# Reordering of the per-chunk split-precision steps (keys, state, attention, projections) on the scalar and vector engines in the attention loop

A Trainium2 kernel in raw Bass, reviewed for correctness before it was run.

## The reference

~~~python
import numpy as np
import jax
import jax.numpy as jnp
def _softmax(x, axis=-1):
    return jax.nn.softmax(x, axis=axis)
def _gelu(x):
    return jax.nn.gelu(x, approximate=True)
def _silu(x):
    return jax.nn.silu(x)
def _sigmoid(x):
    return jax.nn.sigmoid(x)
def _layernorm(x, axis=-1, eps=1e-05):
    m = jnp.mean(x, axis=axis, keepdims=True)
    v = jnp.var(x, axis=axis, keepdims=True)
    return (x - m) / jnp.sqrt(v + eps)
def _scatter_add(tgt, idx, src, axis=0):
    return tgt.at[idx].add(src)
def _segment_sum(src, seg, n):
    return jax.ops.segment_sum(src, seg, n)
kernel_name = 'mk_seq_preln_d1_jaxref_r4_a655c6'
def setup_inputs(seed: int=0):
    np.random.seed(seed)
    _w = jnp.asarray
    def _L0_attn_setup():
        import jax, jax.numpy as jnp
        import numpy as np
        DIM = 512
        HEAD_DIM = 128
        NH = DIM // HEAD_DIM
        CHUNK = 128
        def _forward(x, Wq, bq, Wk, bk, Wv, bv, Wbeta, bbeta, Walpha, balpha):
            B, T, D = x.shape
            H, S, C = (NH, HEAD_DIM, CHUNK)
            q = (x @ Wq + bq).reshape(B, T, H, S)
            k = (x @ Wk + bk).reshape(B, T, H, S)
            v = (x @ Wv + bv).reshape(B, T, H, S)
            k = k / jnp.maximum(jnp.linalg.norm(k, axis=-1, keepdims=True), 1e-12)
            alpha_val = jax.nn.sigmoid(x @ Walpha + balpha).reshape(B, T, H, 1)
            beta = jax.nn.softplus(x @ Wbeta + bbeta).reshape(B, T, H, 1)
            pad = -T % C
            def padt(t):
                return jnp.pad(t, ((0, 0), (0, pad), (0, 0), (0, 0))) if pad else t
            qp, kp, vp = (padt(q), padt(k), padt(v))
            ap, bp = (padt(alpha_val), padt(beta))
            Tp = T + pad
            n = Tp // C
            def ch(t):
                return t.reshape(B, n, C, H, t.shape[-1]).transpose(0, 1, 3, 2, 4)
            qc, kc, vc, bc = (ch(qp), ch(kp), ch(vp), ch(bp))
            cla = jnp.cumsum(jnp.log(ch(ap) + 1e-06), axis=3)
            decay = jnp.exp(cla - jnp.swapaxes(cla, -1, -2))
            causal = jnp.tril(jnp.ones((C, C), dtype=bool))
            decay = jnp.where(causal, decay, 0.0)
            attn = jnp.einsum('bnhcd,bnhed->bnhce', qc, kc) * jnp.swapaxes(bc, -1, -2) * decay
            y_local = jnp.einsum('bnhce,bnhed->bnhcd', attn, vc)
            chunk_decay = jnp.exp(cla)
            cla_end = cla[:, :, :, -1:, :]
            total_decay = jnp.exp(cla_end)
            decay_to_end = jnp.exp(cla_end - cla)
            kw = kc * bc * decay_to_end
            delta = jnp.einsum('bnhcd,bnhce->bnhde', vc, kw)
            state0 = jnp.zeros((B, H, S, S), x.dtype)
            def step(state, inp):
                q_i, yloc_i, cd_i, td_i, d_i = inp
                y_glob = jnp.einsum('bhce,bhde->bhcd', q_i, state) * cd_i
                new_state = state * td_i + d_i
                return (new_state, y_glob + yloc_i)
            xs = (jnp.moveaxis(qc, 1, 0), jnp.moveaxis(y_local, 1, 0), jnp.moveaxis(chunk_decay, 1, 0), jnp.moveaxis(total_decay, 1, 0), jnp.moveaxis(delta, 1, 0))
            final_state, y_chunks = jax.lax.scan(step, state0, xs)
            y = jnp.moveaxis(y_chunks, 0, 1)
            y = y.transpose(0, 1, 3, 2, 4).reshape(B, Tp, D)[:, :T, :]
            surprise = jnp.linalg.norm(y_local, axis=-1).mean(axis=-1)
            surprise = surprise.reshape(B, -1, 1).mean(axis=1, keepdims=True)
            return (y, final_state, surprise, alpha_val)
        def _reference_tuple_inner(x, Wq, bq, Wk, bk, Wv, bv, Wbeta, bbeta, Walpha, balpha):
            return _forward(x, Wq, bq, Wk, bk, Wv, bv, Wbeta, bbeta, Walpha, balpha)
        key = jax.random.key(seed)
        ks = jax.random.split(key, 6)
        B, T = (2, 1024)
        s = 1.0 / np.sqrt(DIM)
        def lin(k, out_dim):
            k1, k2 = jax.random.split(k)
            W = jax.random.uniform(k1, (DIM, out_dim), minval=-s, maxval=s, dtype=jnp.float32)
            b = jax.random.uniform(k2, (out_dim,), minval=-s, maxval=s, dtype=jnp.float32)
            return (W, b)
        Wq, bq = lin(ks[0], NH * HEAD_DIM)
        Wk, bk = lin(ks[1], NH * HEAD_DIM)
        Wv, bv = lin(ks[2], NH * HEAD_DIM)
        Wbeta, bbeta = lin(ks[3], NH)
        Walpha, _ = lin(ks[4], NH)
        balpha = jnp.full((NH,), 2.0, dtype=jnp.float32)
        x = jax.random.normal(ks[5], (B, T, DIM), dtype=jnp.float32)
        return {'x': x, 'Wq': Wq, 'bq': bq, 'Wk': Wk, 'bk': bk, 'Wv': Wv, 'bv': bv, 'Wbeta': Wbeta, 'bbeta': bbeta, 'Walpha': Walpha, 'balpha': balpha}
    _L0_attn_in = _L0_attn_setup()
    def _L0_ffn_setup():
        import jax, jax.numpy as jnp
        import numpy as np
        BLOCK_SIZE = 32
        HIDDEN_SIZE = 512
        MLP_DIM = 4096
        NVFP4_LUT = jnp.array([0.0, 0.5, 1.0, 1.5, 2.0, 3.0, 4.0, 6.0, 0.0, -0.5, -1.0, -1.5, -2.0, -3.0, -4.0, -6.0], dtype=jnp.float32)
        def dequant_nvfp4(W_packed, scales, block=BLOCK_SIZE):
            N = W_packed.shape[0]
            low = W_packed & 15
            high = W_packed >> 4 & 15
            idx = jnp.stack([low, high], axis=-1).reshape(N, -1)
            vals = NVFP4_LUT[idx]
            K = vals.shape[1]
            vals = vals.reshape(N, K // block, block) * scales[:, :, None]
            return vals.reshape(N, K)
        key = jax.random.key(seed)
        ks = jax.random.split(key, 7)
        x = jax.random.normal(ks[0], (4, 32, HIDDEN_SIZE), dtype=jnp.float32)
        gate_W_packed = jax.random.randint(ks[1], (MLP_DIM, HIDDEN_SIZE // 2), 0, 64, dtype=jnp.int32)
        gate_scales = jax.random.uniform(ks[2], (MLP_DIM, HIDDEN_SIZE // BLOCK_SIZE), dtype=jnp.float32) * 0.1 + 0.001
        up_W_packed = jax.random.randint(ks[3], (MLP_DIM, HIDDEN_SIZE // 2), 0, 64, dtype=jnp.int32)
        up_scales = jax.random.uniform(ks[4], (MLP_DIM, HIDDEN_SIZE // BLOCK_SIZE), dtype=jnp.float32) * 0.1 + 0.001
        down_W_packed = jax.random.randint(ks[5], (HIDDEN_SIZE, MLP_DIM // 2), 0, 64, dtype=jnp.int32)
        down_scales = jax.random.uniform(ks[6], (HIDDEN_SIZE, MLP_DIM // BLOCK_SIZE), dtype=jnp.float32) * 0.1 + 0.001
        return {'x': x, 'gate_W_packed': gate_W_packed, 'gate_scales': gate_scales, 'up_W_packed': up_W_packed, 'up_scales': up_scales, 'down_W_packed': down_W_packed, 'down_scales': down_scales}
    _L0_ffn_in = _L0_ffn_setup()
    _d = {'L0_attn_x': _L0_attn_in['x'], 'L0_attn_Wq': _L0_attn_in['Wq'], 'L0_attn_bq': _L0_attn_in['bq'], 'L0_attn_Wk': _L0_attn_in['Wk'], 'L0_attn_bk': _L0_attn_in['bk'], 'L0_attn_Wv': _L0_attn_in['Wv'], 'L0_attn_bv': _L0_attn_in['bv'], 'L0_attn_Wbeta': _L0_attn_in['Wbeta'], 'L0_attn_bbeta': _L0_attn_in['bbeta'], 'L0_attn_Walpha': _L0_attn_in['Walpha'], 'L0_attn_balpha': _L0_attn_in['balpha'], 'L0_ffn_gate_W_packed': _L0_ffn_in['gate_W_packed'], 'L0_ffn_gate_scales': _L0_ffn_in['gate_scales'], 'L0_ffn_up_W_packed': _L0_ffn_in['up_W_packed'], 'L0_ffn_up_scales': _L0_ffn_in['up_scales'], 'L0_ffn_down_W_packed': _L0_ffn_in['down_W_packed'], 'L0_ffn_down_scales': _L0_ffn_in['down_scales']}
    _x0 = _d['L0_attn_x']
    _d['L0_attn_x'] = jax.random.normal(jax.random.fold_in(jax.random.key(seed), 1), (4, 512, 512), dtype=_x0.dtype)
    del _x0
    return _d
def reference(L0_attn_x, L0_attn_Wq, L0_attn_bq, L0_attn_Wk, L0_attn_bk, L0_attn_Wv, L0_attn_bv, L0_attn_Wbeta, L0_attn_bbeta, L0_attn_Walpha, L0_attn_balpha, L0_ffn_gate_W_packed, L0_ffn_gate_scales, L0_ffn_up_W_packed, L0_ffn_up_scales, L0_ffn_down_W_packed, L0_ffn_down_scales):
    def _L0_attn_ref(x, Wq, bq, Wk, bk, Wv, bv, Wbeta, bbeta, Walpha, balpha):
        import jax, jax.numpy as jnp
        import numpy as np
        DIM = 512
        HEAD_DIM = 128
        NH = DIM // HEAD_DIM
        CHUNK = 128
        def _forward(x, Wq, bq, Wk, bk, Wv, bv, Wbeta, bbeta, Walpha, balpha):
            B, T, D = x.shape
            H, S, C = (NH, HEAD_DIM, CHUNK)
            q = (x @ Wq + bq).reshape(B, T, H, S)
            k = (x @ Wk + bk).reshape(B, T, H, S)
            v = (x @ Wv + bv).reshape(B, T, H, S)
            k = k / jnp.maximum(jnp.linalg.norm(k, axis=-1, keepdims=True), 1e-12)
            alpha_val = jax.nn.sigmoid(x @ Walpha + balpha).reshape(B, T, H, 1)
            beta = jax.nn.softplus(x @ Wbeta + bbeta).reshape(B, T, H, 1)
            pad = -T % C
            def padt(t):
                return jnp.pad(t, ((0, 0), (0, pad), (0, 0), (0, 0))) if pad else t
            qp, kp, vp = (padt(q), padt(k), padt(v))
            ap, bp = (padt(alpha_val), padt(beta))
            Tp = T + pad
            n = Tp // C
            def ch(t):
                return t.reshape(B, n, C, H, t.shape[-1]).transpose(0, 1, 3, 2, 4)
            qc, kc, vc, bc = (ch(qp), ch(kp), ch(vp), ch(bp))
            cla = jnp.cumsum(jnp.log(ch(ap) + 1e-06), axis=3)
            decay = jnp.exp(cla - jnp.swapaxes(cla, -1, -2))
            causal = jnp.tril(jnp.ones((C, C), dtype=bool))
            decay = jnp.where(causal, decay, 0.0)
            attn = jnp.einsum('bnhcd,bnhed->bnhce', qc, kc) * jnp.swapaxes(bc, -1, -2) * decay
            y_local = jnp.einsum('bnhce,bnhed->bnhcd', attn, vc)
            chunk_decay = jnp.exp(cla)
            cla_end = cla[:, :, :, -1:, :]
            total_decay = jnp.exp(cla_end)
            decay_to_end = jnp.exp(cla_end - cla)
            kw = kc * bc * decay_to_end
            delta = jnp.einsum('bnhcd,bnhce->bnhde', vc, kw)
            state0 = jnp.zeros((B, H, S, S), x.dtype)
            def step(state, inp):
                q_i, yloc_i, cd_i, td_i, d_i = inp
                y_glob = jnp.einsum('bhce,bhde->bhcd', q_i, state) * cd_i
                new_state = state * td_i + d_i
                return (new_state, y_glob + yloc_i)
            xs = (jnp.moveaxis(qc, 1, 0), jnp.moveaxis(y_local, 1, 0), jnp.moveaxis(chunk_decay, 1, 0), jnp.moveaxis(total_decay, 1, 0), jnp.moveaxis(delta, 1, 0))
            final_state, y_chunks = jax.lax.scan(step, state0, xs)
            y = jnp.moveaxis(y_chunks, 0, 1)
            y = y.transpose(0, 1, 3, 2, 4).reshape(B, Tp, D)[:, :T, :]
            surprise = jnp.linalg.norm(y_local, axis=-1).mean(axis=-1)
            surprise = surprise.reshape(B, -1, 1).mean(axis=1, keepdims=True)
            return (y, final_state, surprise, alpha_val)
        def _reference_tuple_inner(x, Wq, bq, Wk, bk, Wv, bv, Wbeta, bbeta, Walpha, balpha):
            return _forward(x, Wq, bq, Wk, bk, Wv, bv, Wbeta, bbeta, Walpha, balpha)
        return _reference_tuple_inner(x, Wq, bq, Wk, bk, Wv, bv, Wbeta, bbeta, Walpha, balpha)[0]
    def _L0_ffn_ref(x, gate_W_packed, gate_scales, up_W_packed, up_scales, down_W_packed, down_scales):
        import jax, jax.numpy as jnp
        import numpy as np
        BLOCK_SIZE = 32
        HIDDEN_SIZE = 512
        MLP_DIM = 4096
        NVFP4_LUT = jnp.array([0.0, 0.5, 1.0, 1.5, 2.0, 3.0, 4.0, 6.0, 0.0, -0.5, -1.0, -1.5, -2.0, -3.0, -4.0, -6.0], dtype=jnp.float32)
        def dequant_nvfp4(W_packed, scales, block=BLOCK_SIZE):
            N = W_packed.shape[0]
            low = W_packed & 15
            high = W_packed >> 4 & 15
            idx = jnp.stack([low, high], axis=-1).reshape(N, -1)
            vals = NVFP4_LUT[idx]
            K = vals.shape[1]
            vals = vals.reshape(N, K // block, block) * scales[:, :, None]
            return vals.reshape(N, K)
        B, S, H = x.shape
        xt = x.reshape(B * S, H)
        Wg = dequant_nvfp4(gate_W_packed, gate_scales)
        Wu = dequant_nvfp4(up_W_packed, up_scales)
        Wd = dequant_nvfp4(down_W_packed, down_scales)
        gate = jnp.einsum('th,nh->tn', xt, Wg)
        up = jnp.einsum('th,nh->tn', xt, Wu)
        gelu = jnp.tanh(0.7978845608028654 * (gate + 0.044715 * gate ** 3)) * gate * 0.5 + gate * 0.5
        inter = gelu * up
        out = jnp.einsum('tn,hn->th', inter, Wd)
        return out.reshape(B, S, H)
    x = L0_attn_x
    x = x + _L0_attn_ref(_layernorm(x, axis=-1), L0_attn_Wq, L0_attn_bq, L0_attn_Wk, L0_attn_bk, L0_attn_Wv, L0_attn_bv, L0_attn_Wbeta, L0_attn_bbeta, L0_attn_Walpha, L0_attn_balpha)
    x = x + _L0_ffn_ref(_layernorm(x, axis=-1), L0_ffn_gate_W_packed, L0_ffn_gate_scales, L0_ffn_up_W_packed, L0_ffn_up_scales, L0_ffn_down_W_packed, L0_ffn_down_scales)
    return x
_drawn_inputs = setup_inputs
def setup_inputs(seed=0):
    import zlib
    import numpy as np
    out = dict(_drawn_inputs(seed))
    spreads = {'L0_attn_balpha': (2.0, 0.2)}
    factors = {'L0_attn_bbeta': 6.467}
    for name, (base, spread) in spreads.items():
        noise = np.random.default_rng([zlib.crc32(name.encode()), seed]).standard_normal(out[name].shape)
        drawn = base * np.exp(spread * noise) if base else spread * noise
        out[name] = jnp.asarray(drawn.astype(out[name].dtype))
    for name, factor in factors.items():
        out[name] = (out[name] * factor).astype(out[name].dtype)
    return out
~~~

## The kernel before

This version passed the check below.

Parts that the change does not touch are left out, as marked.

~~~python
from contextlib import ExitStack
import concourse.bass as bass
from concourse import mybir
F32 = mybir.dt.float32
F16 = mybir.dt.float16
I32 = mybir.dt.int32
ALU = mybir.AluOpType
ACT = mybir.ActivationFunctionType
NT = 16
NG = 8
NI = NG * 16
XS = 2.0 ** 9
QS = 2.0 ** 10
WS = 2.0 ** 8
IS = 2.0 ** -2
LS = 2.0 ** 8
CODE = WS * 2.0 ** 14
VS = 2.0 ** 4
KS = 2.0 ** 6
AS = 2.0 ** 2
RS = 2.0 ** 4
SS = 2.0 ** -6
SPLIT = 8
# ... lines 24 to 40 left out
KQ = [(kind, h) for h in range(4) for kind in "kq"]
QKV_EARLY = dict(zip((4, 5, 6, 7, 9, 11, 13, 15), [(kind, 0, h) for kind in "kq" for h in range(4)]))
QKV_FIRST = [("k", 1, 2), ("q", 1, 2), ("k", 1, 3), ("q", 1, 3)]
XP = [(0, 0), (1, 0), (0, 1)]
WORDER = {2: 0, 1: 4, 0: 8}
LA, BETA, CD, TD, W2B = 0, 5, 6, 7, 8
GS = 1.0 / (XS * WS)
# ... lines 48 to 57 left out
SEVEN = tuple(range(8, 31))
SEVEN_PAIRS = tuple(m for n in SEVEN for m in (2 * n, 2 * n + 1))
IN_TURN = ("P1", "P2", "P5", "P6", "P3", "P7", "P4")
DEQUANTED = (0, 1, 4, 5, 8, 9)
APART = 6
# ... lines 63 to 68 left out
ILO = {}
for _i in sorted((i for i in range(NI) if i // 4 not in SEVEN), key=nth):
    ILO[_i] = 1 + sum(on_pool(j) == on_pool(_i) for j in ILO)
PRODUCT = {name: n + 1 for n, name in enumerate(("P1", "P5", "P2", "P6", "P7", "P4", "P3"))}
COMBINED = {name: n + 1 for n, name in enumerate(("C11", "C22", "C12"))}
PIECES = {name: n + 1 for n, name in enumerate(("C22", "C21", "even"))}
# ... lines 75 to 86 left out
LAST = 46
def plain(k):
    return k < 6 or k in (10, 11, LAST)
def second(k):
    return not plain(k) and k % 2 == 1
WHI, WLO = {}, {}
for _k in range(48):
# ... lines 94 to 104 left out
FINISHED = {finished_in(k): k for k in range(10, 48)}
# ... lines 106 to 114 left out
def block_kernel(nc, x, wqkv, bqk, bv, wab, bab, codes, scales, out, cla, kept):
    with ExitStack() as ctx:
        def sb(name, shape, dt):
            return ctx.enter_context(nc.sbuf_tensor(name, shape, dt))
        def sem(name):
            return ctx.enter_context(nc.semaphore(name))
        X1 = sb("X1", [128, NT, 512], F32)
        XT = sb("XT", [128, 2, 4, NT * 128], F16)
        WR0 = sb("WR0", [128, 2, 12, 512], F16)
        WR1 = sb("WR1", [128, 2, 12, 512], F16)
        REG = sb("REG", [128, 2, 2, 2048], F32)
# ... lines 126 to 160 left out
        WRX = bigA[:, :].bitcast(F16).rearrange("p (g a s k n) -> p g a s k n", g=2, a=2, s=3, k=2)
        GX = [two(bigD[:, 0:512].bitcast(F16)), two(bigD[:, 512:1024].bitcast(F16))]
        GX = [[two(half_set[:, a, :]) for a in range(2)] for half_set in GX]
# ... lines 164 to 170 left out
        WDX = [[sides(E3[:, 0:512]), sides(E3[:, 512:1024]), XT[:, :, 0:2, 1792:2048]],
# ... lines 172 to 182 left out
        TB = [REG[:, b % 2, b // 2, :].bitcast(F16).rearrange("p (a t k n) -> p a t k n", a=2, t=4, k=2)
              for b in range(4)]
        WR = [WR0, WR1]
        def sums_in(buf, at):
            return [buf[:, q // 2, at + 2 * (q % 2):at + 2 * (q % 2) + 2, :].bitcast(F32) for q in range(4)]
        R = [sums_in(WR1, 8), [two(REG[:, 1, 1, 512 * q:512 * q + 512]) for q in range(4)],
# ... lines 189 to 200 left out
        PS = [ctx.enter_context(nc.psum_tensor(f"ps{i}", [128, 512], F32)) for i in range(8)]
# ... lines 202 to 299 left out
        def updated(T):
            n = 3 * (T // 4) + T % 4 + 1
            return (s_state, n) if T < SPLIT else (s_full["state"], n - 6)
        def downs_done(g):
            return (s_dn, 16 * g + 16) if 4 * g < SEVEN[0] else (s_seven, group_of_downs(g))
# ... lines 305 to 310 left out
        def _(eng):
# ... lines 312 to 407 left out
            def head(T):
# ... lines 409 to 413 left out
                cs = slice(128 * c, 128 * c + 128)
                if T >= SPLIT:
                    pe.wait_ge(s_setup, 8)
                for h in range(4):
                    if T < SPLIT:
                        t = eng.transpose(PS[kn][:, 128 * h:128 * h + 128], kT[:, b % 2, h, cs], ident[:, :])
                    else:
# ... lines 421 to 429 left out
                for h in range(4):
                    scores = PS[4][:, 128 * h:128 * h + 128]
                    if T < SPLIT:
                        mm = eng.matmul(scores, kT[:, b % 2, h, cs], qT[:, b % 2, h, cs], start=True, stop=True)
                    else:
# ... lines 435 to 438 left out
            def mid(T):
                b, c = T // 4, T % 4
                pe.wait_ge(s_qkv["v"], T + 1)
                def weighted(bank, left, left_h, h):
                    hs = slice(128 * h, 128 * h + 128)
                    if T < SPLIT:
                        return eng.matmul(bank[:, hs], left[:, hs], vv[:, c, hs], start=True, stop=True)
                    for lp, vp in ((0, 0), (0, 1), (1, 0)):
# ... lines 447 to 449 left out
                def state_part():
                    yg = bank_of["yg", T] = banks.take(pe, (s_x1, 3 * b + c))
                    pe.wait_ge(s_state, 3 * b + c)
                    for h in range(4):
                        hs, cs = slice(128 * h, 128 * h + 128), slice(128 * c, 128 * c + 128)
                        if T < SPLIT:
                            mm = eng.matmul(PS[yg][:, hs], qT[:, b % 2, h, cs], st[:, (T - 1) % 2, hs], start=True,
                                            stop=True)
# ... lines 458 to 462 left out
                if c < 3:
# ... lines 464 to 467 left out
                    mm.then_inc(s_dl, 1)
                if c >= 1 and T >= SPLIT:
                    state_part()
                yl = bank_of["yl", T] = banks.take(pe, (s_yla, T + 1))
# ... lines 472 to 474 left out
                mm.then_inc(s_yl, 1)
                if c >= 1 and T < SPLIT:
                    state_part()
            def weights(k, nib):
# ... lines 479 to 626 left out
            def down(n, tt, js=(0, 1, 2, 3)):
# ... lines 628 to 632 left out
                for j in js:
# ... lines 634 to 636 left out
                    for p, (ip, wp) in enumerate(((0, 0), (0, 1), (1, 0))):
                        mm = eng.matmul(PS[bank][:, :], ih[:, ip, 128 * tt:128 * tt + 128], buf[:, wp, at(j), :],
                                        start=(j == 0 and p == 0), stop=(j == end and p == 2))
                if end is not None:
                    mm.then_inc(s_dn, 1)
            def down_last(js):
# ... lines 643 to 679 left out
            for T in range(NT):
                i, fill = T - APART, fills(T)
                head(T)
                for f in fill:
                    qkv(*f)
                    if f == fill[0] and T == 0:
                        decay(1)
                if T == 10:
# ... lines 688 to 730 left out
        def _(eng):
# ... lines 732 to 735 left out
            def weights_high(j, ks):
                for k in ks:
                    ac.wait_ge(s_wv[k] if j == 2 else s_w[j], 16)
                    eng.mul(wq[:, 0, k, 512 * j:512 * j + 512], wsrc[j][:, k, :], QS).then_inc(s_wqh, 1)
            def project(kind, b, h):
                if kind == "q":
                    ac.wait_ge(s_const, 64)
# ... lines 743 to 787 left out
            def value_high(T):
                ac.wait_ge(s_value, T - SPLIT + 1)
                ac.wait_ge(s_yl, T - 3)
                eng.copy(vvh[T % 4][:, 0, :], PS[bank_of["v", T // 4, T % 4]][:, :]).then_inc(s_vhi, 1)
            def keys_high(T):
                n = 3 * (T // 4) + T % 4
                if T % 4 < 3:
# ... lines 795 to 797 left out
            def attention_high(T):
                ac.wait_ge(s_att, T - SPLIT + 1)
                ac.wait_ge(s_yl, T)
                eng.copy(att_h[:, 0, :], PS[4][:, :]).then_inc(s_ahi, 1)
# ... lines 802 to 859 left out
                        ac.wait_ge(*downs_done(g - 2))
                    eng.copy(buf[:, 0, 2 * (k % 6) + nib, :], floats(k)[:, nib, :]).then_inc(s_whi, 1)
            def dq_first(k):
                base, buf = k % 6 * 2, WR[k // 6 % 2]
                ac.wait_ge(s_dq, 6 * k + 6)
                if k == 6:
                    ac.wait_ge(s_mm["v"], 16)
                elif k == 8:
                    ac.wait_ge(s_dn, 12)
                else:
                    ac.wait_ge(*downs_done(k // 6 - 2))
                if k == 14:
                    ac.wait_ge(s_tlo, 12)
                if k == 16:
                    ac.wait_ge(s_tlo, 16)
                eng.copy(tiles(buf[:, 0, base:base + 2, :], 0), tiles(floats(k), 0)).then_inc(s_whi, 1)
            def dq_second(k):
                base, buf = k % 6 * 2, WR[k // 6 % 2]
                for nib in range(2):
                    ac.wait_ge(s_dq, 6 * k + 5 + nib)
                    eng.copy(buf[:, 0, base + nib, :], wf2[:, nib, :]).then_inc(s_whi, 1)
            def dequant(k):
                if plain(k):
                    dq_mul(k)
                else:
                    (dq_second if second(k) else dq_first)(k)
            def dq_sums(k, first=0, last=4):
                g, base = k // 6, k % 6 // 2 * 4
                kind = ("gate", "up", "down")[base // 4]
                a11, a21, a12 = tiles(floats(k), 0), tiles(floats(k), 1), tiles(wf2, 0)
                def high(j):
                    return wide(kind, g, 0, j).rearrange("p k (u n) -> p k u n", u=2)
                first_sum = flat4(WR0[:, 0, 7, :]) if k == LAST + 1 else tiles(WR[g % 2][:, 0, base:base + 2, :], 1)
                parts = [(flat4(tS), high(1)), (a21, first_sum), (a11, high(0)), (a12, high(2))]
                if kind == "down":
                    ac.wait_ge(s_kept[(g + 1) % 2], 16)
                    ac.wait_ge(s_tlo, 16)
                if k == LAST + 1:
                    ac.wait_ge(s_prod, pair_base("up", 55, 7) + 7)
                if k == 7:
                    ac.wait_ge(s_turn["n2"], NT)
                if k == 13:
                    ac.wait_ge(s_tlo, 12)
                for j in range(first, last):
                    ac.wait_ge(s_chain, 4 * (pair_count(k) - 1) + j + 1)
                    eng.copy(parts[j][1], parts[j][0]).then_inc(s_shi, 1)
            def token_sums(b, first=0, last=4):
                ac.wait_ge(s_T, 4 * b + 4)
                ac.wait_ge(s_yg, 9 if b == 0 else 12)
                if b == 3:
                    ac.wait_ge(s_tlo, 8)
                for t, q in list(enumerate((0, 3, 1, 2)))[first:last]:
                    eng.copy(TB[b][:, 0, t], R[b][q]).then_inc(s_thi, 1)
            def snapshot(kind, m, name):
                v = vals[kind]
                start = {"P1": v[:, 0, 0:256], "P6": v[:, 0, 256:512], "P7": v[:, 1, 256:512]}[name]
                if m == 8:
                    if kind == "gate":
                        ac.wait_ge(s_dq, 60)
                    else:
                        ac.wait_ge(s_yl, NT)
                        ac.wait_ge(s_dl, 12)
                else:
                    ac.wait_ge(s_gelu if kind == "gate" else s_inter, piece(m - 1, "even"))
                ac.wait_ge(s_prod, pair_base(kind, m, 7) + PRODUCT[name])
                eng.copy(start, half_bank(kind, name)).then_inc(s_snap, 1)
            weights_high(2, [0, 1])
            turn("n1", 0)
            weights_high(2, [2, 3])
            turn("n1", 1)
            turn("n1", 2)
            weights_high(1, [0])
            turn("n1", 3)
            weights_high(1, [1, 2, 3])
            ac.wait_ge(s_const, 64)
            eng.mul(wab_h[:, 0, :, :], wab_f[:, :, :], QS).then_inc(s_wabh, 1)
            for T in range(4, NT):
                if T - 1 in QKV_EARLY:
                    project(*QKV_EARLY[T - 1])
                if T == 5:
                    weights_high(0, range(4))
                turn("n1", T)
            project(*QKV_EARLY[NT - 1])
            gates()
            project("q", 1, 0)
            decay(0)
            project("q", 1, 1)
            dk = 0
            for T in range(NT):
                fill = fills(T)
                norms_of_k(T)
                if T + 1 < NT:
                    decay(T + 1)
                if T > SPLIT and T % 4:
                    state_high(T - 1)
                for f in fill:
                    project(*f)
                if T >= SPLIT:
                    keys_high(T)
                    attention_high(T)
                if SPLIT <= T + 3 < NT:
                    value_high(T + 3)
                if T >= APART:
                    act_tile(T - APART)
                if T >= 1:
                    turn("n2", T - 1)
                if T in DEQUANTED:
                    dequant(dk)
                    dk += 1
                if T == 15:
                    token_sums(0)
            act_tile(10)
            dequant(6)
            act_tile(11)
            turn("n2", NT - 1)
            dequant(7)
            dq_sums(7, 0, 2)
            act_tile(12)
            dq_sums(7, 2, 4)
            dequant(8)
            ac.wait_ge(s_gu["gate"], 14)
            gelu(13, pair(13)[0][:, :])
            dequant(9)
            inter_high(13)
            dq_sums(9, 0, 2)
            token_sums(1)
            for i in (14, 15):
                ac.wait_ge(s_gu["gate"], i + 1)
                gelu(i, pair(i)[0][:, :])
            inter_high(14)
            dq_sums(9, 2, 4)
            inter_high(15)
            for m in range(8, NI // 2):
                oo, ee = 2 * m + 1, 2 * m
                done, g, summed = pair_base("gate", m, 3), m // 8, second_before(m)
                snapshot("gate", m, "P1")
                if m - 1 in SEVEN_PAIRS:
                    operands_high(m - 1)
                elif m > 8:
                    inter_high(oo - 2)
                    inter_high(ee - 2)
                snapshot("gate", m, "P6")
                snapshot("gate", m, "P7")
                if m - 1 in SEVEN_PAIRS:
                    sums_high(m - 1)
                ac.wait_ge(s_comb, done + COMBINED["C22"])
                gelu(oo, vals["gate"][:, 1, 256:512], 256)
                ac.wait_ge(s_prod, pair_base("gate", m, 7) + PRODUCT["P4"])
                gelu(oo, half_bank("gate", "P4"))
                if summed:
                    dq_sums(summed, 0, 2)
                elif m >= 12 and m in FINISHED:
                    dequant(FINISHED[m])
                snapshot("up", m, "P1")
                ac.wait_ge(s_comb, done + COMBINED["C12"])
                gelu(ee, vals["gate"][:, 0, :])
                if m in (10, 12):
                    token_sums(m // 2 - 3, 0, 2)
                snapshot("up", m, "P6")
                if m in (10, 12):
                    token_sums(m // 2 - 3, 2, 4)
                if summed:
                    dq_sums(summed, 2, 3)
                snapshot("up", m, "P7")
                if summed:
                    dq_sums(summed, 3, 4)
                if m < 12 or m % 8 == 7 and m in FINISHED:
                    dequant(FINISHED[m])
            inter_high(NI - 1)
            inter_high(NI - 2)
        @block.vector
        def _(eng):
            dv = Waits(eng)
            def stats(tag, T):
                s = T % 2
                if tag == "n1":
                    dv.wait_ge(s_x[(0, 4, 5, 6)[T] if T < 4 else T // 4], 16)
                else:
                    dv.wait_ge(*x1(T))
                eng.bn_stats(bst[:, s, :], X1[:, T, :]).then_inc(s_stat[tag], 1)
                dv.wait_ge(s_stat[tag], 2 * T + 1)
                eng.bn_aggr(mv[:, s, :], bst[:, s, :]).then_inc(s_stat[tag], 1)
            def apply(tag, T):
                s = T % 2
                dv.wait_ge(s_rstd[tag], 2 * T + 2)
                if T >= 2:
                    dv.wait_ge(s_turn[tag], T - 1)
                elif tag == "n2":
                    dv.wait_ge(s_turn["n1"], NT - 1 + T)
                eng.tensor_scalar(xh[:, s, :], X1[:, T, :], mv[:, s, 0:1], rs[:, s, 1:2], ALU.subtract,
                                  ALU.mult).then_inc(s_xh[tag], 1)
            def turn_low(tag, T):
                hi, lo = (XT[:, a, :, 128 * T:128 * T + 128] for a in range(2))
                dv.wait_ge(s_hi[tag], T + 1)
                eng.tensor_tensor(lo, h4(PS[bank_of[tag, T]][:, :]), hi, ALU.subtract).then_inc(s_lo[tag], 1)
            def weights_low(j, ks):
                for k in ks:
# ... lines 1057 to 1059 left out
                    eng.scalar_tensor_tensor(lo, wsrc[j][:, k, :], QS, hi, ALU.mult, ALU.subtract).then_inc(s_wql, 1)
            def project(kind, b, h):
                f, done = 1.0 / (XS * QS), 4 * b + h + 1
                if kind == "v":
                    dv.wait_ge(s_const, 64)
                    dv.wait_ge(s_mm["v"], done)
                    bank = PS[bank_of["v", b, h]][:, :]
                    if done <= SPLIT:
                        if b >= 1:
                            dv.wait_ge(s_yl, done - 4)
# ... lines 1070 to 1074 left out
                elif kind == "k" and b >= 1:
# ... lines 1076 to 1082 left out
                    eng.tensor_scalar(kT[:, b % 2, h, :], PS[bank_of["k", b, h]][:, :], f, bqk_s[:, 4 + h:5 + h],
                                      ALU.mult, ALU.add).then_inc(s_qkv["k"], 1)
            def project_low(kind, b, h):
                if kind in "qk" and b >= 2:
                    parts = (qh if kind == "q" else kh)[b % 2]
                    dv.wait_ge(s_part[kind], 4 * b + h - 7)
                    eng.tensor_tensor(parts[:, 1, h, :], PS[bank_of[kind, b, h]][:, :], parts[:, 0, h, :],
                                      ALU.subtract).then_inc(s_qkv[kind], 1)
            def state_low(T):
                n = 3 * (T // 4) + T % 4
                dv.wait_ge(s_part["state"], n - 5)
                eng.scalar_tensor_tensor(st_h[:, 1, :], st_f, SS, st_h[:, 0, :], ALU.mult,
                                         ALU.subtract).then_inc(s_state, 1)
            def value_low(T):
                dv.wait_ge(s_vhi, T - SPLIT + 1)
                eng.tensor_tensor(vvh[T % 4][:, 1, :], PS[bank_of["v", T // 4, T % 4]][:, :], vvh[T % 4][:, 0, :],
                                  ALU.subtract).then_inc(s_qkv["v"], 1)
            def keys_low(T):
                n = 3 * (T // 4) + T % 4
                if T % 4 < 3:
                    dv.wait_ge(s_khi, n - 5)
                    eng.tensor_tensor(kwb_h[:, 1, :], PS[bank_of["kn", T]][:, :], kwb_h[:, 0, :],
                                      ALU.subtract).then_inc(s_kw, 1)
            def attention_low(T):
                dv.wait_ge(s_ahi, T - SPLIT + 1)
                eng.tensor_tensor(att_h[:, 1, :], PS[4][:, :], att_h[:, 0, :], ALU.subtract).then_inc(s_attn, 1)
            def S(i):
                return sm[:, i, :].rearrange("p (t h) -> p t h", h=4)
            def gates():
# ... lines 1112 to 1147 left out
                dv.wait_ge(s_gatev, 15)
                split = slice(4 * SPLIT, 4 * NT)
                eng.tensor_scalar(sm[:, CD, split], sm[:, CD, split], 1.0 / (RS * KS * VS * SS), None,
                                  ALU.mult).then_inc(s_gatev, 1)
# ... lines 1152 to 1154 left out
            def weigh_keys(T):
                b, c, s = T // 4, T % 4, T % 2
                if c < 3:
# ... lines 1158 to 1161 left out
                    by = kn_s[:, s, 4, :].unsqueeze(2).broadcast_to([128, 4, 128])
                    if T >= SPLIT:
                        eng.tensor_tensor(keys, keys, by, ALU.mult).then_inc(s_keyw, 1)
                        return
# ... lines 1166 to 1168 left out
            def weigh(T):
                s = T % 2
                dv.wait_ge(s_S, T + 1)
                dv.wait_ge(s_decw, T + 1)
                if T >= SPLIT:
                    eng.scalar_tensor_tensor(PS[4][:, :], PS[4][:, :], AS / RS, dec[:, s, :], ALU.mult,
                                             ALU.mult).then_inc(s_att, 1)
# ... lines 1176 to 1179 left out
            def mid(T):
                b, c, s = T // 4, T % 4, T % 2
                if c < 3:
                    dl = PS[bank_of["dl", T]]
                    dv.wait_ge(s_dl, 3 * b + c + 1)
                    if c == 0:
                        if T >= 4:
                            dv.wait_ge(s_yg, 3 * b)
                        new = s_state if T < SPLIT else s_full["state"]
                        eng.tensor_copy(st[:, s, :] if T < SPLIT else st_f, dl[:, :]).then_inc(new, 1)
                    else:
                        new = s_state if T < SPLIT else s_full["state"]
                        old_st, new_st = (st[:, 1 - s, :], st[:, s, :]) if T < SPLIT else (st_f, st_f)
                        dv.wait_ge(s_state, 3 * b + c)
                        if c == 2:
# ... lines 1195 to 1201 left out
                dv.wait_ge(s_yl, T + 1)
                if T >= SPLIT:
                    eng.scalar_tensor_tensor(X1[:, T, :], PS[bank_of["yl", T]][:, :], 1.0 / (AS * VS), X1[:, T, :],
                                             ALU.mult, ALU.add).then_inc(s_yla, 1)
# ... lines 1206 to 1223 left out
            def inter_low(i):
                if not on_pool(i):
                    ih = slot(i)
                    dv.wait_ge(s_ihi, nth(i))
# ... lines 1228 to 1235 left out
            def gather(n, tt):
                T = row(n, tt)
# ... lines 1238 to 1264 left out
                eng.tensor_tensor(tsum[:, 3, :], o[:, 0:256], tsum[:, 1, :], ALU.subtract).then_inc(s_dsum, 1)
            def dq_bits(k):
                s, codes_ = place(k), codes_in(k)
                dv.wait_ge(s_codes[s], loaded(k))
                if k:
                    dv.wait_ge(s_dq, 6 * k)
                if k == 6:
                    for sm7, value in freed7:
                        dv.wait_ge(sm7, value)
                eng.tensor_scalar(codes_, raw[s], 4097, None, ALU.mult).then_inc(s_dq, 1)
                dv.wait_ge(s_dq, 6 * k + 1)
                eng.tensor_scalar(raw[s], codes_, 12, -0x7FFF8000, ALU.logical_shift_left,
                                  ALU.bitwise_and).then_inc(s_dq, 1)
                dv.wait_ge(s_dq, 6 * k + 2)
                eng.tensor_scalar(codes_, codes_, 9, 0x0E000E00, ALU.logical_shift_left,
                                  ALU.bitwise_and).then_inc(s_dq, 1)
                dv.wait_ge(s_dq, 6 * k + 3)
                eng.tensor_tensor(codes_, codes_, raw[s], ALU.bitwise_or).then_inc(s_dq, 1)
            def dq_finish(k):
                s, dst = place(k), wf2 if second(k) else floats(k)
                dv.wait_ge(s_scales[s], loaded(k))
                dv.wait_ge(s_dq, 6 * k + 4)
                if second(k):
                    dv.wait_ge(s_wlo, WLO[k - 1][1])
                    if k == 7:
                        dv.wait_ge(s_turn["n2"], NT)
                    dv.wait_ge(s_wsum, pair_count(k) - 1)
                elif k in (12, 14):
                    dv.wait_ge(s_kept[1], 16)
                    dv.wait_ge(s_wlo, WLO[11][1])
                    dv.wait_ge(s_wsum, 2)
                elif k > 14:
                    dv.wait_ge(s_wsum, pair_count(k) - 2)
                elif k and second(k - 1):
                    dv.wait_ge(s_wsum, pair_count(k - 1))
                for nib in range(2):
                    if 0 < k < 12 and not second(k) and not second(k - 1):
                        dv.wait_ge(s_wlo, WLO[k - 1][nib])
                    eng.scalar_tensor_tensor(dst[:, nib, :], codes_in(k).bitcast(F16)[:, nib::2], CODE, scl[s],
                                             ALU.mult, ALU.mult).then_inc(s_dq, 1)
            def token_sums(b, first=0, last=4):
                dv.wait_ge(s_R, 4 * b + 4)
                steps = ((0, 1, 0), (1, 3, 1), (3, 3, 0), (2, 2, 3))
                for n, (out, x, y) in list(enumerate(steps))[first:last]:
                    if n:
                        dv.wait_ge(s_T, 4 * b + n)
                    eng.tensor_tensor(R[b][out], R[b][x], R[b][y], ALU.subtract).then_inc(s_T, 1)
            def combine(kind, m, name):
                v, end = vals[kind], {"C11": "P2", "C22": "P5", "C12": "P3"}[name]
                c = {"C11": v[:, 0, 0:256], "C12": v[:, 0, 256:512], "C22": v[:, 1, 256:512]}[name]
                dv.wait_ge(s_snap, pair_base(kind, m, 3) + {"C11": 1, "C12": 2, "C22": 3}[name])
                dv.wait_ge(s_prod, pair_base(kind, m, 7) + PRODUCT[end])
                eng.tensor_tensor(c, c, half_bank(kind, end), ALU.add).then_inc(s_comb, 1)
            stats("n1", 0)
            stats("n1", 1)
            apply("n1", 0)
            apply("n1", 1)
            turn_low("n1", 0)
            stats("n1", 2)
            turn_low("n1", 1)
            weights_low(2, [0])
            apply("n1", 2)
            weights_low(2, [1, 2, 3])
            stats("n1", 3)
            turn_low("n1", 2)
            apply("n1", 3)
            project("v", 0, 0)
            weights_low(1, [0])
            turn_low("n1", 3)
            project("v", 0, 1)
            weights_low(1, [1, 2, 3])
            dv.wait_ge(s_const, 64)
            dv.wait_ge(s_wabh, 1)
            eng.scalar_tensor_tensor(wab_h[:, 1, :, :], wab_f[:, :, :], QS, wab_h[:, 0, :, :], ALU.mult,
                                     ALU.subtract).then_inc(s_wab, 1)
            stats("n1", 4)
            for T in range(4, NT):
                if T + 1 < NT:
                    stats("n1", T + 1)
                apply("n1", T)
                if T < 6:
                    project("v", 0, T - 2)
                if 5 <= T < 8:
                    weights_low(0, [[0, 1], [2], [3]][T - 5])
                if T > 5:
                    turn_low("n1", T - 2)
            turn_low("n1", NT - 2)
            turn_low("n1", NT - 1)
            gates()
            project("k", 1, 0)
            eng.tensor_scalar(bqr[:, :], bqk_s[:, :], RS, None, ALU.mult).then_inc(s_bqr, 1)
            dq_bits(0)
            dk = 0
            for T in range(NT):
                i, fill = T - APART, fills(T)
                weigh_keys(T)
                if T == 0:
                    weigh(T)
                if T == 1:
                    weigh(T)
                if T in DEQUANTED:
                    dq_finish(dk)
                    dk += 1
                if T >= 2:
                    weigh(T)
                if T >= 1:
                    apply("n2", T - 1)
                for f in fill:
                    project(*f)
                if T == 4:
                    eng.tensor_scalar(bvb[:, :], bvb[:, :], VS, None, ALU.mult).then_inc(s_bvb, 1)
                if T >= SPLIT:
                    keys_low(T)
                    attention_low(T)
                if T > SPLIT and T % 4:
                    state_low(T - 1)
                for f in fill:
                    project_low(*f)
                if SPLIT <= T + 3 < NT:
                    value_low(T + 3)
                if T == 10:
                    for tt in range(4):
                        gather(0, tt)
                if i >= 0:
                    act_tile(i)
                    if T >= 14:
                        gather(1, T - 14)
                    turn_low("n2", T - 1)
                    mid(T)
                else:
                    mid(T)
                    if T >= 1:
                        turn_low("n2", T - 1)
                if T + 1 in DEQUANTED:
                    dq_bits(dk)
                if T == 13:
                    token_sums(0, 0, 2)
                if T == 14:
                    token_sums(0, 2, 4)
            dq_bits(6)
            apply("n2", NT - 1)
            dq_finish(6)
            act_tile(10)
            dq_bits(7)
            act_tile(11)
            turn_low("n2", NT - 1)
            dq_finish(7)
            gather(1, 2)
            gather(1, 3)
            dq_bits(8)
            act_tile(12)
            gather(2, 0)
            gather(2, 1)
            dq_finish(8)
            dq_bits(9)
            gather(2, 2)
            gather(2, 3)
            dq_finish(9)
            token_sums(1)
            for i in range(13, 16):
                act_tile(i)
            for m in range(8, NI // 2):
                oo, ee, n = 2 * m + 1, 2 * m, m // 2 - 1
                done = pair_base("up", m, 3)
                combine("gate", m, "C11")
                combine("gate", m, "C22")
                if m >= 12 and m in FINISHED:
                    dq_finish(FINISHED[m])
                if n in SEVEN:
                    for name in (("P1", "P2"), ("P3", "P7"))[m % 2]:
                        into_rows(n, name)
                else:
                    gather(n, 2 * m % 4)
                if m in (9, 11):
                    token_sums(m // 2 - 2, 0, 2)
                if m in (10, 12):
                    token_sums(m // 2 - 3, 2, 4)
                combine("gate", m, "C12")
                if m < 12:
                    dq_bits(FINISHED[m])
                elif m + 1 in FINISHED:
                    dq_bits(FINISHED[m + 1])
                combine("up", m, "C11")
                if m < 12:
                    dq_finish(FINISHED[m])
                if n in SEVEN and m % 2 == 0:
                    into_rows(n, "P5")
                combine("up", m, "C22")
                dv.wait_ge(s_comb, done + COMBINED["C22"])
                inter(oo, vals["up"][:, 1, 256:512], piece(m, "C22"), 256)
                dv.wait_ge(s_prod, pair_base("up", m, 7) + PRODUCT["P4"])
                inter(oo, half_bank("up", "P4"), piece(m, "C21"))
                if n in SEVEN:
                    into_rows(n, ("P6", "P4")[m % 2])
                else:
                    gather(n, 2 * m % 4 + 1)
                combine("up", m, "C12")
                dv.wait_ge(s_comb, done + COMBINED["C12"])
                inter(ee, vals["up"][:, 0, :], piece(m, "even"))
                if m in SEVEN_PAIRS:
                    operand_sums(m)
            inter_low(NI - 1)
            inter_low(NI - 2)
            for j in range(3):
                gather(NI // 4 - 1, j)
            for cut in (slice(0, 256), slice(256, 512)):
                if cut.start:
                    dv.wait_ge(s_dn, row_done(NI // 4 - 1, 3))
                else:
                    dv.wait_ge(s_half, 1)
                last_row = X1[:, row(NI // 4 - 1, 3), cut]
                eng.scalar_tensor_tensor(last_row, last_half(cut), 1.0 / (WS * IS), last_row, ALU.mult,
                                         ALU.add).then_inc(s_ev if cut.start else s_done, 1)
        @block.gpsimd
        def _(eng):
# ... lines 1480 to 1507 left out
            def decay_mask(T):
                s = T % 2
                pl.wait_ge(s_dec, T + 1)
                eng.affine_select(out=h4(dec[:, s, :]), in_=h4(dec[:, s, :]), compare_op=ALU.is_ge, fill=0.0,
                                  base=0, pattern=[[0, 4], [1, 128]], channel_multiplier=-1).then_inc(s_mask, 1)
            def head(T):
# ... lines 1514 to 1518 left out
                eng.tensor_scalar(kn_s[:, s, 1, :], kn_s[:, s, 0, :],
                                  1e-24 * (RS * RS if T >= SPLIT else 1.0), None, ALU.max).then_inc(s_kscale, 1)
                pl.wait_ge(s_kscale, 4 * T + 1)
                eng.tensor_tensor(kn_s[:, s, 2, :], kn_s[:, s, 1, :], half[:, :], ALU.pow).then_inc(s_kscale, 1)
# ... lines 1523 to 1617 left out
            pl.wait_ge(s_setup, 3)
            eng.affine_select(out=ident[:, :], in_=ident[:, :], compare_op=ALU.not_equal, fill=1.0,
                              base=0, pattern=[[-1, 128]], channel_multiplier=1).then_inc(s_setup, 1)
            eng.affine_select(out=upper[:, :], in_=ones[:, :], compare_op=ALU.is_ge, fill=0.0,
                              base=0, pattern=[[1, 128]], channel_multiplier=-1).then_inc(s_setup, 1)
            eng.affine_select(out=lower[:, :], in_=ones[:, :], compare_op=ALU.is_gt, fill=0.0,
                              base=0, pattern=[[-1, 128]], channel_multiplier=1).then_inc(s_setup, 1)
            pl.wait_ge(s_setup, 6)
# ... lines 1626 to 1663 left out
            for m in range(8, NI // 2):
# ... lines 1665 to 1677 left out
                if summed:
                    if c != 7:
                        dq_last_sum(summed)
                    dq_sums(summed)
                if k and not second(k):
                    dequant(k)
                    if c in (2, 5):
# ... lines 1685 to 1801 left out
def kernel(**inputs):
# ... lines 1803 to 1827 left out
    args = [nc.dram_tensor(k, v.shape, mybir.dt.from_np(v.dtype), kind="ExternalInput").ap() for k, v in arrays.items()]
    out = nc.dram_tensor("y", (2048, 512), F32, kind="ExternalOutput").ap()
    cla = nc.dram_tensor("cla", (8192,), F32).ap()
    kept = nc.dram_tensor("kept", (4, 128, 4, 512), F32).ap()
# ... lines 1832 to 1835 left out
~~~

## The change

For chunks in the second half the kernel carries keys, state, scores and projections as fp16 high and low parts, with ScalarE making the high part and VectorE the residue. The change shortens the handoffs between the two engines. ScalarE makes the key highs before the projections, while VectorE does the state residue and the split key projections right after `weigh_keys` and interleaves the residues of keys, split keys and attention in the order in which ScalarE delivers their highs. The other projections (values, second-block keys) move behind `attention_low`, off the critical path.

~~~diff
--- before.py
+++ after.py
@@ -951,12 +951,13 @@
                 if T + 1 < NT:
                     decay(T + 1)
                 if T > SPLIT and T % 4:
                     state_high(T - 1)
+                if T >= SPLIT:
+                    keys_high(T)
                 for f in fill:
                     project(*f)
                 if T >= SPLIT:
-                    keys_high(T)
                     attention_high(T)
                 if SPLIT <= T + 3 < NT:
                     value_high(T + 3)
                 if T >= APART:
@@ -1356,9 +1357,14 @@
             dq_bits(0)
             dk = 0
             for T in range(NT):
                 i, fill = T - APART, fills(T)
+                split_k = [f for f in fill if f[0] == "k" and f[1] >= 2]
                 weigh_keys(T)
+                if T > SPLIT and T % 4:
+                    state_low(T - 1)
+                for f in split_k:
+                    project(*f)
                 if T == 0:
                     weigh(T)
                 if T == 1:
                     weigh(T)
@@ -1368,19 +1374,20 @@
                 if T >= 2:
                     weigh(T)
                 if T >= 1:
                     apply("n2", T - 1)
-                for f in fill:
-                    project(*f)
+                if T >= SPLIT:
+                    keys_low(T)
+                for f in split_k:
+                    project_low(*f)
+                if T >= SPLIT:
+                    attention_low(T)
                 if T == 4:
                     eng.tensor_scalar(bvb[:, :], bvb[:, :], VS, None, ALU.mult).then_inc(s_bvb, 1)
-                if T >= SPLIT:
-                    keys_low(T)
-                    attention_low(T)
-                if T > SPLIT and T % 4:
-                    state_low(T - 1)
                 for f in fill:
-                    project_low(*f)
+                    if f not in split_k:
+                        project_low(*f)
+                        project(*f)
                 if SPLIT <= T + 3 < NT:
                     value_low(T + 3)
                 if T == 10:
                     for tt in range(4):
~~~

## The check

The check is the build for the chip, then a run in the instruction-level simulator with its race detector on. The run must end, and the outputs must be finite and agree with the reference within bounds. The ways it can end:

A. it passes
B. a data race: two accesses to the same memory (SBUF, PSUM or DRAM) that nothing orders, a PSUM bank conflict among them
C. a semaphore race: a wait that different increments can meet, or an increment or clear that is not ordered with a wait and can change what the wait sees
D. deadlock or hang: instructions wait on each other for ever, whether the build finds the cycle, the simulator stops, or the run times out
E. NaN or inf turns up in an output or on the way
F. wrong values: finite, but they differ from the reference by more than the check allows
G. a read of memory that was never written or still holds another tile's data, or an access out of bounds
H. the build refuses the kernel: no space, an operand or instruction that the hardware rules do not allow, or a check of the builder such as low-precision accumulation
I. the chip stops the program with an error

## The review, before the run

The arithmetic of each helper is untouched. Only program order on two engines changes, so the risks are a lost implicit order on one engine and a new wait cycle.

**Trips 0 to 3.** `split_k` is empty, because the fills there are second-block ones. `project_low` does nothing for b < 2, and no `T >= SPLIT` branch runs. VectorE's order is effectively the old one.

**State.** `state_low(T - 1)` still follows `mid(T - 1)`, which updates `st_f`, and still precedes `mid(T)`. It waits `s_part["state"]` from `state_high(T - 1)`. ScalarE reaches that after `norms_of_k(T)` and `decay(T + 1)`. Where `T % 4 < 3`, `weigh_keys(T)` already depends on the norms. `decay(T + 1)` uses the other `dec` half and should need nothing that VectorE does after trip T - 1. What `decay(T + 1)` waits for is not shown, so a small deadlock chance remains. Increments of `s_state` keep their order.

**Keys.** `keys_high(T)` waits on the key weighting, issued first on VectorE. `keys_low(T)` waits `s_khi`. The order of `s_kw` is unchanged.

**Split k.** `project` for k now precedes `weigh(T)` and waits `s_mm["k"]`, which PE raises after `head(T)`. That is a cycle only if the bank PE takes is released by later VectorE work of the same trip. With five rotating banks, the earlier holders should be from trip T-1. The residue waits `s_part["k"]`, as before.

**q residues and values.** `project_low` for q follows `attention_low`, and ScalarE runs `project` before `attention_high`, so the q high is made before its residue is due. `value_high(T + 3)` waits for VectorE's value projection, which still precedes `value_low(T + 3)`. The swap of `project_low` and `project` per entry is harmless, since no remaining entry needs both on VectorE.

**The value bias `bvb`: least trusted.** At T == 4 VectorE rescales it in place:

`eng.tensor_scalar(bvb[:, :], bvb[:, :], VS, None, ALU.mult).then_inc(s_bvb, 1)`

Value projections with `done <= SPLIT` need the plain bias; later ones need it times `VS` = 16. Previously the whole `for f in fill: project(*f)` loop ran before this line. Now every fill outside `split_k`, values included, runs after it.

The question is whether trip 4 carries a value with `done <= 8`. The body of `fills` is not shown, but the rest constrains it:
- `value_high(T + 3)` at T = 5 needs value tile 8, so that tile is filled by trip 5.
- Tile 8 cannot have been in trip 4 of the working version, because it would have stood ahead of the rescale there.
- The reuse wait `dv.wait_ge(s_yl, done - 4)` also fits tile T+3 filled at trip T. Tile 7 needs `s_yl` at 4, which `mid(3)` supplies.

So trip 4 very probably carries `("v", 1, 3)`, with `done` = 8. The rescale sat just behind the projection loop to let that projection read the old bias.

In the new order this projection reads `bvb` right after an in-place write on the same engine. Its visible waits are `s_const`, `s_mm["v"]` and `s_yl`; none covers the rescale. The `s_bvb` wait presumably sits only in the branch for `done > SPLIT`. A q residue may stand between, but it waits on ScalarE and does not order the write.

Program order does not suffice: the Trainium skill's VectorE page says the drain between DVE ops does not make a same-engine read-after-write safe. The kernel itself waits on its own semaphores in such places (`s_stat`, `s_dq`, `s_T`). The race detector should report this unordered pair at trip 4.

If it did not, tile 7 (batch 1, last 128 tokens) would get 16 times its value bias: up to about 0.7, against a projection spread of about 0.58. That would be wrong values at the end.

**Other.** Shapes, dtypes, allocations and instruction forms are unchanged, so no new build refusal, unwritten read or NaN source appears.

A 0.15, B 0.63, C 0.02, D 0.07, E 0.01, F 0.10, G 0.01, H 0.005, I 0.005

Forecast: B.

## The result

The version failed with a data race.

~~~text
RaceCondition: Single-core race (core 0)
READ(bigC) without proper synchronization with prior op WRITE(bigC) which is DVE instruction #180, but this READ is only synchronized with DVE instructions through #174.
Prior Instruction I-12835 : DVE TensorScalarPtr out=[dt.float32@bigC_set+512:[[1024, 128], [1, 512]]] in=[dt.float32@bigC_set+512:[[1024, 128], [1, 512]], 16] op0=AluOpType.mult reverse0=False op1=AluOpType.bypass reverse1=False apply_transpose=False is_tensor_scalar_addr=False is_scalar_tensor_tensor=False is_tensor_tensor_scan=False negate_second_output=False  update:S[s_bvb]++1
Current Instruction I-12839 : DVE TensorScalarPtr wait:S[s_mm_v]>=8 out=[dt.float32@vv_set+1536:[[2048, 128], [1, 512]]] in=[dt.float32@ps1_set:[[512, 128], [1, 512]], 0.0000019073486328125, dt.float32@bigC_set+512:[[1024, 128], [1, 512]]] op0=AluOpType.mult reverse0=False op1=AluOpType.add reverse1=False apply_transpose=False is_tensor_scalar_addr=False is_scalar_tensor_tensor=True is_tensor_tensor_scan=False negate_second_output=False  update:S[s_v]++1
~~~

## The repair

A later version passed the same check. Against the failing version:

~~~diff
--- before.py
+++ after.py
@@ -1375,24 +1375,24 @@
                     weigh(T)
                 if T >= 1:
                     apply("n2", T - 1)
                 if T >= SPLIT:
                     keys_low(T)
                 for f in split_k:
                     project_low(*f)
                 if T >= SPLIT:
                     attention_low(T)
-                if T == 4:
-                    eng.tensor_scalar(bvb[:, :], bvb[:, :], VS, None, ALU.mult).then_inc(s_bvb, 1)
                 for f in fill:
                     if f not in split_k:
                         project_low(*f)
                         project(*f)
+                if T == 4:
+                    eng.tensor_scalar(bvb[:, :], bvb[:, :], VS, None, ALU.mult).then_inc(s_bvb, 1)
                 if SPLIT <= T + 3 < NT:
                     value_low(T + 3)
                 if T == 10:
                     for tt in range(4):
                         gather(0, tt)
                 if i >= 0:
                     act_tile(i)
                     if T >= 14:
                         gather(1, T - 14)
~~~

## Which parts matter

Each of these was run through the same check:

- only the part of the repair at lines 1384 to 1385 (from `if T == 4:`) of the failing version: deadlocked ("DeadlockException: Deadlock detected! / simulate(): machine quiescent with 44 timeline(s) still parked — deadlock: /   core 0 I-10318: parked on SemWait { wait: SyncWait { sync_type: semaphore, id: 163, ant_name: Some("s_value"), wait_mode: sem_ge_imm, wait_value: Some(1), wait_reg: None }, receive_overhead_ns: 4 }")
- only the part of the repair at lines 1390 to 1390 (from `if SPLIT <= T + 3 < NT:`) of the failing version: failed with a data race, as before

## Why

**The fault.** VectorE rescales the value bias in place once:

`eng.tensor_scalar(bvb[:, :], bvb[:, :], VS, None, ALU.mult).then_inc(s_bvb, 1)`

The change left this line under `if T == 4:` but moved every fill outside `split_k` behind it, value projections included. In the version before, `for f in fill: project(*f)` stood in front of it.

**Reading the message.** The prior write, DVE instruction #180, is the rescale: multiply by 16 over `bigC_set+512`, in place, with `update:S[s_bvb]++1`. The current read has `wait:S[s_mm_v]>=8`. In `project`, `done = 4 * b + h + 1`, so `done` = 8 is `("v", 1, 3)`, value tile 7. The rest agrees:
- The output `vv_set+1536` is the fourth 512-wide slot.
- The factor 0.0000019073486328125 is 2^-19, which is `1.0 / (XS * QS)`.
- The added operand is the rescaled memory.

The read is ordered only with DVE instructions through #174, six short of the rescale. The visible waits on its path are `s_const`, `s_mm["v"]` and `s_yl`, and none comes from the rescale.

**The trip.** The rescale runs in trip 4 only, and the repair moves it past the fill loop of that same trip. For that move to remove the pair, tile 7's projection must be in trip 4's fill. An earlier trip's projection would already precede the rescale in the failing version. A later one would still follow it in the repaired version.

**The repair.** It deletes the rescale above the loop and puts it back below. The two halves were also run alone, and neither suffices:
- Only the deletion deadlocked. The waiter shown is parked on `s_value` at 1. That matches `ac.wait_ge(s_value, T - SPLIT + 1)` in `value_high(8)`, which ScalarE calls in its trip 5 through `value_high(T + 3)`. The rescale is the only shown line that raises `s_bvb`. The likely chain is that VectorE's projection of tile 8 waits for `s_bvb` before it raises `s_value`, but those lines are left out.
- Only the insertion raced as before, because the first rescale still stood in front of the projection. It would also have multiplied the bias by `VS` twice.

Both halves are therefore needed, and together they are one move.

**Cure or silence.** The move is a cure. Tile 7 belongs to the `done <= SPLIT` group, which takes the plain bias, and it now reads `bvb` before the rescale. A wait on `s_bvb` in front of that projection should quiet the race report, but it would fix the wrong order in place and give tile 7 a bias 16 times too large (not run).

**Unrelated lines.** The earlier `keys_high`, the earlier `state_low`, the `split_k` projections and residues, and the swap of `project_low` and `project` all remain in the version that passed. They have nothing to do with the failure.

**Not settled.** The run stopped at the race, so the wrong values it would have led to were not seen. What stands between the rescale and the read in the instruction stream is not shown.

## On a chip

Yes, by the code: the projection follows the rescale on VectorE, so tile 7 (batch 1, last 128 tokens) would mostly get 16 times its value bias, and that row block of the output would be wrong. The Trainium skill's page on VectorE adds that the drain between two DVE ops does not protect a same-engine read after a write, so some columns could still see the old bias if no other VectorE operation stands between the two. No chip run is shown.

## The review in hindsight

The review was right in both the place and the letter. The deciding step was to treat `bvb` as having two meanings and to ask which value tiles need each one. The body of `fills` is left out, so it narrowed the trip from other lines: `value_high(T + 3)` needs tile 8 by trip 5, the working version could not have had tile 8 in trip 4, and `s_yl` at `done - 4` fits tile T+3 filled in trip T. The tool's `s_mm_v>=8` confirms tile 7.

Listing the waits on that path, `s_const`, `s_mm["v"]` and `s_yl`, then showed that none covers the rescale.

The bank and decay concerns behind its 0.07 for a deadlock were left open. The repaired version keeps those reorderings and passes, so they were unfounded.

## What to carry to other kernels

When work is moved within a loop body, look for one-time in-place updates between the old and the new place, and list which readers need the value before and which after. A reader of the old value may carry no wait for the update, because its place in the code can be its only protection. If a moved read that needs the old value now follows the write, restore the order rather than make the read wait for the write, since that wait would only fix the wrong value in place. Program order on VectorE does not by itself make a read after a write safe.
